# A change to a kernel

A Trainium2 kernel in Tile. Each change is traced through the code before it is run; then its result is given, and at the end why.

## The reference

~~~python
import numpy as np
import jax
import jax.numpy as jnp
def _softmax(x, axis=-1):
    return jax.nn.softmax(x, axis=axis)
def _gelu(x):
    return jax.nn.gelu(x, approximate=True)
def _silu(x):
    return jax.nn.silu(x)
def _sigmoid(x):
    return jax.nn.sigmoid(x)
def _layernorm(x, axis=-1, eps=1e-05):
    m = jnp.mean(x, axis=axis, keepdims=True)
    v = jnp.var(x, axis=axis, keepdims=True)
    return (x - m) / jnp.sqrt(v + eps)
def _scatter_add(tgt, idx, src, axis=0):
    return tgt.at[idx].add(src)
def _segment_sum(src, seg, n):
    return jax.ops.segment_sum(src, seg, n)
kernel_name = 'mk_gnn_ffn_d1_gnn_r32_d85fd0'
def setup_inputs(seed: int=0):
    np.random.seed(seed)
    _w = jnp.asarray
    def _rec_inputs():
        import jax
        import jax.numpy as jnp
        _gk = jax.random.key(seed)
        x = -6.415e-05 + 1 * jax.random.normal(jax.random.fold_in(_gk, 1), (625, 512), jnp.float32)
        _s = jax.random.randint(jax.random.fold_in(_gk, 2), (5000,), 0, 625, jnp.int32)
        _d = jax.random.randint(jax.random.fold_in(_gk, 3), (5000,), 0, 625, jnp.int32)
        _loop = jnp.arange(625, dtype=jnp.int32)
        src = jnp.concatenate([_s, _d, _loop])
        dst = jnp.concatenate([_d, _s, _loop])
        _o = jnp.argsort(dst, stable=True)
        src = src[_o]
        dst = dst[_o]
        edge_type_8 = jax.random.randint(jax.random.fold_in(_gk, 12), (10625,), 0, 8, jnp.int32)
        return (x, src, dst, edge_type_8)
    x, src, dst, edge_type_8 = _rec_inputs()
    def _L0_gnn_setup():
        import jax, jax.numpy as jnp
        import numpy as np
        N = 625
        E = 5000
        D = 512
        R = 8
        key = jax.random.key(seed)
        ks = jax.random.split(key, 8)
        inp = {'input': jax.random.normal(ks[0], (N, D), dtype=jnp.float32), 'heads': jax.random.randint(ks[1], (E,), 0, N), 'tails': jax.random.randint(ks[2], (E,), 0, N), 'rel': jax.random.randint(ks[3], (E,), 0, R), 'W_self': jax.random.normal(ks[4], (D, D), dtype=jnp.float32) * 0.03, 'b_self': jnp.zeros((D,), dtype=jnp.float32), 'W_rel': jax.random.normal(ks[5], (2 * R, D, D), dtype=jnp.float32) * 0.03, 'b_rel': jnp.zeros((2 * R, D), dtype=jnp.float32)}
        return inp
    _L0_gnn_all = _L0_gnn_setup()
    _L0_gnn_in = {k: v for k, v in _L0_gnn_all.items() if k in ('W_self', 'b_self', 'W_rel', 'b_rel')}
    del _L0_gnn_all
    def _L0_ffn_setup():
        import jax, jax.numpy as jnp
        import numpy as np
        B, S, H, E, F, TOP_K = (4, 64, 512, 16, 1024, 2)
        def _moe_forward(inputs, router_w, gate_w, up_w, down_w):
            b, s, h = inputs.shape
            x = inputs.reshape(-1, h)
            T = x.shape[0]
            router_logits = x @ router_w.T
            top_vals, top_idx = jax.lax.top_k(router_logits, TOP_K)
            weights = jax.nn.softmax(top_vals.astype(jnp.float32), axis=-1)
            combine = jnp.zeros((T, router_w.shape[0]), jnp.float32)
            combine = combine.at[jnp.arange(T)[:, None], top_idx].set(weights)
            def step(acc, ew):
                wg, wu, wd, ce = ew
                hid = jax.nn.silu(x @ wg) * (x @ wu)
                y = hid @ wd
                return (acc + ce[:, None] * y, None)
            out0 = jnp.zeros_like(x)
            out, _ = jax.lax.scan(step, out0, (gate_w, up_w, down_w, combine.T))
            return (out.reshape(b, s, h), router_logits, top_idx)
        key = jax.random.key(seed)
        k0, k1, k2, k3, k4 = jax.random.split(key, 5)
        scale = 0.02
        return {'inputs': jax.random.normal(k0, (B, S, H), dtype=jnp.float32), 'router_w': jax.random.normal(k1, (E, H), dtype=jnp.float32) * scale, 'gate_w': jax.random.normal(k2, (E, H, F), dtype=jnp.float32) * scale, 'up_w': jax.random.normal(k3, (E, H, F), dtype=jnp.float32) * scale, 'down_w': jax.random.normal(k4, (E, F, H), dtype=jnp.float32) * scale}
    _L0_ffn_all = _L0_ffn_setup()
    _L0_ffn_in = {k: v for k, v in _L0_ffn_all.items() if k in ('router_w', 'gate_w', 'up_w', 'down_w')}
    del _L0_ffn_all
    return {'x': x, 'src': src, 'dst': dst, 'edge_type_8': edge_type_8, 'L0_gnn_W_self': _L0_gnn_in['W_self'], 'L0_gnn_b_self': _L0_gnn_in['b_self'], 'L0_gnn_W_rel': _L0_gnn_in['W_rel'], 'L0_gnn_b_rel': _L0_gnn_in['b_rel'], 'L0_ffn_router_w': _L0_ffn_in['router_w'], 'L0_ffn_gate_w': _L0_ffn_in['gate_w'], 'L0_ffn_up_w': _L0_ffn_in['up_w'], 'L0_ffn_down_w': _L0_ffn_in['down_w']}
def reference(x, src, dst, edge_type_8, L0_gnn_W_self, L0_gnn_b_self, L0_gnn_W_rel, L0_gnn_b_rel, L0_ffn_router_w, L0_ffn_gate_w, L0_ffn_up_w, L0_ffn_down_w):
    import jax
    import jax.numpy as jnp
    def _L0_gnn_ref(input, heads, tails, rel, W_self, b_self, W_rel, b_rel):
        import jax, jax.numpy as jnp
        import numpy as np
        N = 625
        E = 5000
        D = 512
        R = 8
        h_self = input @ W_self.T + b_self
        H_all = jnp.einsum('rod,nd->rno', W_rel, input) + b_rel[:, None, :]
        msg_to_heads = H_all[rel, tails]
        msg_to_tails = H_all[rel + R, heads]
        agg = jax.ops.segment_sum(msg_to_heads, heads, num_segments=N) + jax.ops.segment_sum(msg_to_tails, tails, num_segments=N)
        return jax.nn.relu(h_self + agg)
    def _L0_ffn_ref(inputs, router_w, gate_w, up_w, down_w):
        import jax, jax.numpy as jnp
        import numpy as np
        B, S, H, E, F, TOP_K = (4, 64, 512, 16, 1024, 2)
        def _moe_forward(inputs, router_w, gate_w, up_w, down_w):
            b, s, h = inputs.shape
            x = inputs.reshape(-1, h)
            T = x.shape[0]
            router_logits = x @ router_w.T
            top_vals, top_idx = jax.lax.top_k(router_logits, TOP_K)
            weights = jax.nn.softmax(top_vals.astype(jnp.float32), axis=-1)
            combine = jnp.zeros((T, router_w.shape[0]), jnp.float32)
            combine = combine.at[jnp.arange(T)[:, None], top_idx].set(weights)
            def step(acc, ew):
                wg, wu, wd, ce = ew
                hid = jax.nn.silu(x @ wg) * (x @ wu)
                y = hid @ wd
                return (acc + ce[:, None] * y, None)
            out0 = jnp.zeros_like(x)
            out, _ = jax.lax.scan(step, out0, (gate_w, up_w, down_w, combine.T))
            return (out.reshape(b, s, h), router_logits, top_idx)
        out, router_logits, selected_experts = _moe_forward(inputs, router_w, gate_w, up_w, down_w)
        return out
    x = x + _L0_gnn_ref(_layernorm(x, axis=-1), src, dst, edge_type_8, L0_gnn_W_self, L0_gnn_b_self, L0_gnn_W_rel, L0_gnn_b_rel)
    x = x + _L0_ffn_ref(_layernorm(x, axis=-1)[None], L0_ffn_router_w, L0_ffn_gate_w, L0_ffn_up_w, L0_ffn_down_w)[0]
    return x
_drawn_inputs = setup_inputs
def setup_inputs(seed=0):
    import zlib
    import numpy as np
    out = dict(_drawn_inputs(seed))
    spreads = {'L0_gnn_b_self': (0.0, 0.334), 'L0_gnn_b_rel': (0.0, 0.1)}
    factors = {'L0_ffn_router_w': 3.696,
     'L0_ffn_gate_w': 3.525,
     'L0_ffn_up_w': 3.447,
     'L0_ffn_down_w': 3.456}
    for name, (base, spread) in spreads.items():
        noise = np.random.default_rng([zlib.crc32(name.encode()), seed]).standard_normal(out[name].shape)
        drawn = base * np.exp(spread * noise) if base else spread * noise
        out[name] = jnp.asarray(drawn.astype(out[name].dtype))
    for name, factor in factors.items():
        out[name] = (out[name] * factor).astype(out[name].dtype)
    return out
~~~

## The kernel

This version passes the check below. Parts that the changes do not touch are left out, as marked.

~~~python
from contextlib import ExitStack, nullcontext
from itertools import chain, islice
import concourse.bass as bass
import concourse.tile as tile
from concourse import mybir
from concourse.bass import ds, ts
from concourse._compat import with_exitstack
F32 = mybir.dt.float32
BF16 = mybir.dt.bfloat16
F16 = mybir.dt.float16
I32 = mybir.dt.int32
U32 = mybir.dt.uint32
# ... lines 13 to 16 left out
P = 128
N = 625
NT = 5
NP = NT * P
E = 10625
EC = 84
EP = EC * P
D = 512
KD = D // P
R = 8
NX = 16
F = 1024
KF = F // P
EPS = 1e-5
STAGES = ((8,), (4, 7, 8))
CAPS = (((18, 18, 18, 18, 16),), ((8, 8, 8, 8, 7), (7, 7, 7, 7, 6), (3, 3, 3, 3, 3)))
NCH = 88
NOSLOT = 120 * P
AHEAD = 20
HP = P // 2
# ... lines 37 to 44 stand in the diff
SG = 6
CG = 4
AWAY = 4096.0
@with_exitstack
def kernel_body(
    ctx: ExitStack,
# ... lines 51 to 63 left out
    out: bass.AP,
):
    nc = tc.nc
    PSUM = bass.MemoryType.PSUM
    dram = ctx.enter_context(tc.tile_pool(name="dram", bufs=1, space=bass.MemoryType.DRAM))
    const = ctx.enter_context(tc.tile_pool(name="const", bufs=1))
# ... lines 70 to 75 stand in the diff
    gnn = ctx.enter_context(ExitStack())
    act = gnn.enter_context(tc.tile_pool(name="act", bufs=1))
    h_tab = [dram.tile([R * NP, D], F32, name=f"h_tab{d}") for d in range(2)]
    hn_rows = dram.tile([NP, D], F32, name="hn_rows")
    xs = act.tile([P, NT, D], F32, name="xs")
# ... lines 81 to 95 left out
    before = const.tile([P, P], BF16, name="before")
    nc.vector.tensor_scalar(before, diff, 0.0, None, op0=ALU.is_gt)
    ones = const.tile([P, P], BF16, name="ones")
# ... lines 99 to 101 left out
    count_f = const.tile([P, P], F32, name="count_f")
# ... lines 103 to 109 left out
    def layernorm(o, xs, tiles, of=None):
# ... lines 111 to 128 left out
        for i, j in enumerate(tiles):
            to, row = o[:, j, :], xs[:, j, :]
            if of:
                to, row = of(to), row.rearrange("p (k q i) -> p k q i", q=NQ, i=Q)
# ... lines 133 to 144 left out
    quarter = ract.tile([P, 1], F32, name="quarter")
# ... lines 146 to 148 left out
    told = ract.tile([P, NT, 2, 5], BF16, name="told")
# ... lines 150 to 155 left out
        token_i[:, NT - 1 :], token_i[:, NT - 1 :], valid, None, op0=ALU.mult
    )
    bits = ract.tile([P, NT], I32, name="bits")
    for q, (what, by) in enumerate(((ALU.logical_shift_right, 3), (ALU.bitwise_and, 7))):
# ... lines 160 to 177 stand in the diff
        wd = pool.tile([P, KF, D], F32, name="wd")
        for t, w in ((wgu[:, :, 0, :], gate_w), (wgu[:, :, 1, :], up_w), (wd, down_w)):
# ... lines 180 to 194 stand in the diff
            load = nc.sync.dma_start(wt, w.rearrange("(k p) o -> p k o", p=P))
            loads.append(load.ins)
            bt = gw.tile([P, D], F32, name="bt")
            nc.sync.dma_start(bt, b[None, :].to_broadcast([P, D]))
            return wt, bt
# ... lines 200 to 206 stand in the diff
                nc.tensor.transpose(pT[:, k, :], xn[:, j, ts(k, P)], ident)
            nc.scalar.copy(xT[:, :, ts(j, P)], pT)
        def linear(wt, j):
            o = pg.tile([P, D], F32, name="o", tag="gu")
            for k in range(KD):
                nc.tensor.matmul(o, xT[:, k, ts(j, P)], wt[:, k, :], start=(k == 0), stop=(k == KD - 1))
# ... lines 213 to 223 left out
        found = [
            (gact.tile([P, NCH], I32, name="rows", tag=f"rows{d}"), gact.tile([P, NCH], F32, name="node", tag=f"node{d}"))
            for d in range(2)
        ]
        def sort(d):
            key, other = (src_i, dst_i) if d == 0 else (dst_i, src_i)
            rows, node = found[d]
# ... lines 231 to 250 left out
            cell = gsort.tile([P, EC], F32, name="cell")
# ... lines 252 to 306 left out
            for g in range(EC // SG):
                cs = ts(g, SG)
                at = gsort.tile([P, SG, P], F16, name="at")
# ... lines 310 to 342 left out
            nc.vector.tensor_scalar(node, got[:, 0, :], 0.0, float(-P), op0=ALU.is_equal, op1=ALU.mult)
            nc.vector.tensor_tensor(node, node, low_i, ALU.add)
        plan = []
        for d in range(2):
            c = 0
            for g, caps in enumerate(CAPS[d]):
# ... lines 349 to 356 stand in the diff
                g = gin.tile([P, D], F32, name="g")
                nc.gpsimd.indirect_dma_start(
# ... lines 359 to 388 stand in the diff
            nc.vector.tensor_tensor(agg[:, ts(j, D)], agg[:, ts(j, D)], m, ALU.add)
        pieces = chain(sort(0), sort(1))
        next(pieces)
        for r in range(R):
            for _ in relation(0, r):
                next(pieces, None)
        for _ in pieces:
            pass
        missed_b = gsort.tile([P, 2], BF16, name="missed_b")
        nc.vector.tensor_copy(missed_b, missed)
        pc = pr.tile([P, 2], F32, name="pc", tag="pT")
        nc.tensor.matmul(pc, ones, missed_b, start=True, stop=True)
# ... lines 401 to 443 stand in the diff
            nc.vector.max(top[:, j, :], lg[:, j, :])
            nc.vector.max_index(idx[:, j, :], top[:, j, :], lg[:, j, :])
            nc.vector.tensor_tensor(
                hot2[:, j],
                (count_f if j < NT - 1 else count_v)[:, None, :NX].to_broadcast([P, 2, NX]),
                idx[:, j, :2, None].to_broadcast([P, 2, NX]),
# ... lines 450 to 455 stand in the diff
        def place_of(j, place):
            own = small.tile([P, 2, NX], F32, name="own")
            nc.vector.tensor_tensor(
                own, hot2[:, j], place[:, j, None, :].to_broadcast([P, 2, NX]), ALU.mult
            )
            own_f = small.tile([P, 2], F32, name="own_f")
            nc.vector.tensor_reduce(own_f, own, AX.X, ALU.add)
# ... lines 463 to 544 stand in the diff
                for k in range(KF):
                    nc.tensor.matmul(y[: n * Q, :], hidT[:, k, :], wd[:, k, :], start=(k == 0), stop=(k == KF - 1))
                rows, width, to = n * Q, D, out
            else:
                for k in range(KF):
                    for h in range(2):
                        nc.tensor.matmul(
                            y[ts(h, HP), : D // 2], hidT[:, k, :], wd[:, k, ts(h, D // 2)],
# ... lines 553 to 564 stand in the diff
            nc.vector.tensor_scalar(row, token, 0.0, AWAY, op0=ALU.is_equal, op1=ALU.mult)
            nc.vector.tensor_tensor(row, row, token, ALU.add)
            nc.vector.tensor_scalar(row, row, -1.0, None, op0=ALU.add)
            return row
        def by_slot(add, row, step, n):
            for g in range(n):
                nc.vector.tensor_copy(
                    add[ts(g, Q), :], row[ts(g, Q), :].rearrange("p (i s) -> p i s", s=step)[:, :, g]
                )
        def summed(who, name):
            n = who.shape[1]
            weight = mact.tile([P, n], F32, name=f"weight{name}")
            nc.vector.tensor_tensor(weight, who[:, :, 0], who[:, :, 1], ALU.add)
            nc.vector.tensor_tensor(weight, weight, who[:, :, 2], ALU.add)
            return weight
        def softmax():
# ... lines 581 to 586 left out
            wt2 = mact.tile([P, NT, 2], F32, name="wt2")
            nc.vector.reciprocal(wt2[:, :, 0], den)
            nc.vector.tensor_tensor(wt2[:, :, 1], ex, wt2[:, :, 0], ALU.mult)
            nc.vector.tensor_scalar(wt2[:, NT - 1], wt2[:, NT - 1], valid, None, op0=ALU.mult)
            nc.vector.tensor_copy(told[:, :, :, 2], wt2)
# ... lines 592 to 602 stand in the diff
        nc.vector.scalar_tensor_tensor(key, place[:, NT, :], float(NX), tie, op0=ALU.mult, op1=ALU.add)
        less = mact.tile([P, NX, NX], F32, name="less")
        nc.vector.tensor_tensor(
            less,
            key[:, None, :].to_broadcast([P, NX, NX]),
            key[:, :, None].to_broadcast([P, NX, NX]),
# ... lines 609 to 613 left out
        nc.vector.tensor_tensor(
# ... lines 615 to 617 left out
            ALU.is_equal,
        )
        nc.vector.tensor_tensor(
            turn, turn, count_f[0:1, None, :NX].to_broadcast([1, NX, NX]), ALU.mult
        )
        whose_f = mact.tile([1, NX], F32, name="whose_f")
# ... lines 624 to 629 stand in the diff
        r3, r4, r5 = RANKS[0], RANKS[0] + RANKS[1], RANKS[0] + RANKS[1] + RANKS[2]
        past = 512.0
        for first, units, a, b in (
# ... lines 633 to 639 stand in the diff
            if a:
                nc.vector.scalar_tensor_tensor(t, rank, float(b), t, op0=ALU.add, op1=ALU.mult)
                nc.vector.tensor_tensor(start, start, t, ALU.add)
            else:
                nc.vector.scalar_tensor_tensor(start, t, float(b), start, op0=ALU.mult, op1=ALU.add)
        nc.vector.tensor_scalar(start, start, float(Q), None, op0=ALU.mult)
        def each(v):
            return v[:, None, :].to_broadcast([P, NT, NX])
        def units_of(place, cap, start):
# ... lines 649 to 666 left out
            for i in range(2):
                nc.vector.tensor_tensor(pick[:, :, i], hot2[:, :, i], slot, ALU.mult)
            slot_f = mact.tile([P, 2 * NT], F32, name="slot_f")
            nc.vector.tensor_reduce(slot_f, pick.rearrange("p j i e -> p (j i) e"), AX.X, ALU.add)
            slot_i = mact.tile([P, 2 * NT], I32, name="slot_i")
            nc.vector.tensor_copy(slot_i, slot_f)
            nc.vector.tensor_scalar(slot_i, slot_i, 5, None, op0=ALU.logical_shift_right)
# ... lines 674 to 679 stand in the diff
            nc.vector.tensor_tensor(
                mine,
                count_f[:, None, :n].to_broadcast([P, 2 * NT, n]),
                unit[:, :, None].to_broadcast([P, 2 * NT, n]),
                ALU.is_equal,
            )
            return mine
        def table(mine, what, pw, name):
            n, m = mine.shape[2], what.shape[3]
            val = mact.tile([P, 2 * NT, n, m], BF16, name=f"val{name}")
            nc.vector.tensor_tensor(
                val,
                mine[:, :, :, None].to_broadcast([P, 2 * NT, n, m]),
                what.rearrange("p j i q -> p (j i) q")[:, :, None, :].to_broadcast([P, 2 * NT, n, m]),
                ALU.mult,
            )
            for c in range(2 * NT):
                mm = nc.tensor.matmul(pw, at[:, c, :], val[:, c], start=(c == 0), stop=(c == 2 * NT - 1))
            return mm.ins
        def rows_to_get(who, name):
# ... lines 700 to 704 left out
            piece = mact.tile([P, n], F32, name=f"piece{name}")
            nc.vector.tensor_scalar(piece, token, float(NQ), quarter, op0=ALU.mult, op1=ALU.add)
            get = mact.tile([P, n], I32, name=f"get{name}")
            nc.vector.tensor_scalar(get, piece, 0.0, None, op0=ALU.max)
# ... lines 709 to 749 stand in the diff
        for n, c, e in ((4, C4, C3), (3, C3, C5 + 3), (2, C5 + 3, NU)):
            adds[n] = mact.tile([P, (e - c) // n], I32, name=f"adds{n}")
            by_slot(adds[n], to_row[:, c:e], n, n)
# ... lines 753 to 769 left out
        rows = []
# ... lines 771 to 774 left out
        for _ in range(ahead):
# ... lines 776 to 778 left out
        for r, c, n in blocks:
            if r != held:
# ... lines 781 to 784 left out
                wgu, wd = load_expert(e)
                held = r
            hidT = hidden(n)
            for g in range(n):
                with tc.issue_after(last_hid):
                    xbT = turned(rows.pop(0))
# ... lines 791 to 793 left out
            if waiting is not None:
                down(*waiting)
            i = (c - first[n]) // n
            waiting = (wd, hidT, n, adds[n][:, i : i + 1])
        down(*waiting)
# ... lines 799 to 814 left out
        def all_again():
            room = wts[0].tile([P, KD, 2, F], F32, name="wgu").rearrange("p k s f -> p (k s f)")
            xs, hn, xT = (room[:, i * NT * D : (i + 1) * NT * D] for i in range(3))
            xs, hn = (t.rearrange("p (j d) -> p j d", j=NT) for t in (xs, hn))
            xT = xT.rearrange("p (k n) -> p k n", k=KD)
            ws = wts[0].tile([P, KF, D], F32, name="wd")
# ... lines 821 to 826 left out
            for j in range(NT):
                pT = pr.tile([P, KD, P], F32, name="pT")
# ... lines 829 to 836 left out
            with tc.For_i(0, EC, 1) as c:
                for d, key, other in ((0, src_i, dst_i), (1, dst_i, src_i)):
# ... lines 839 to 844 left out
                    g = work.tile([P, D], F32, name="ys")
                    nc.gpsimd.indirect_dma_start(
                        out=g, out_offset=None, in_=h_tab[d],
                        in_offset=bass.IndirectOffsetOnAxis(ap=message, axis=0),
                    )
                    for j in range(NT):
                        to = work.tile([P, P], F32, name="xb", bufs=10)
                        nc.vector.tensor_scalar(to, count_f, float(j * P), node, op0=ALU.add, op1=ALU.is_equal)
                        m = py.tile([P, D], F32, name="m", tag="y")
                        nc.tensor.matmul(m, to, g, start=True, stop=True)
                        nc.vector.tensor_tensor(hn[:, j, :], hn[:, j, :], m, ALU.add)
# ... lines 856 to 862 stand in the diff
            none = row("none")
            nc.vector.memset(none, 0.0)
            blocks_past(*units_of(place, none, none))
        with tc.issue_after(last_hid):
            blocks_past(side, ends)
# ... lines 868 to 873 left out
        with loops(n_rest, 1, "0 or 1"):
            with loops(n_again, 1, "0 or 1"):
                all_again()
            with loops(n_more, NOV, "the blocks past each expert's slots, of 2 * 625 pairs") as b:
# ... lines 878 to 881 left out
                wgu, wd = load_expert(e_val)
                pw = py.tile([P, NQ, 5], F32, name="pw", tag="y")
# ... lines 884 to 888 left out
                weight = summed(who[:, :, 2:], "_b")
                add = mact.tile([P, 1], I32, name="add_b")
                by_slot(add, rows_to_add(token, "_b"), NQ, NQ)
                hidT = hidden(NQ)
                for g in range(NQ):
                    o, _ = gate_up(wgu, turned(fetch(get_i[:, g : g + 1])))
                    gated(o, weight[:, g : g + 1], hidT, g)
                down(wd, hidT, NQ, add)
def kernel(x, src, dst, edge_type_8, L0_gnn_W_self, L0_gnn_b_self, L0_gnn_W_rel, L0_gnn_b_rel,
# ... lines 898 to 921 left out
    args = [
        nc.dram_tensor(k, v.shape, mybir.dt.from_np(v.dtype), kind="ExternalInput").ap()
        for k, v in arrays.items()
    ]
    args.append(nc.dram_tensor("out_0", (NP, D), F32, kind="ExternalOutput").ap())
# ... lines 927 to 930 left out
~~~

## The check

Each version is built for the chip and then run in the instruction-level simulator with its race detector on. The run must end, and the outputs must be finite and agree with the reference within bounds. A version can fail by a data race, a semaphore race, a deadlock, NaN or inf, wrong values, a read of memory that it has not written, or a refusal by the build. The simulator fills memory that was never written with NaN and refuses most reads of bytes that still belong to an earlier tile. Tile gives a tile its slot at its first write; tiles of one tag take their slots in the order in which the code first writes them, while other ready work may be reordered; a deadlock over slots is found when the kernel is built. The race detector takes semaphore waits and drains, with what follows from them, as order. Queue order serves between TensorE's matmuls and transposes, except in the row-tile case below; on another engine it does not order a compute instruction's write after an earlier compute instruction's read, whatever the distance. It also counts as data races, when nothing orders them, two engines on one PSUM bank and 32-partition quadrant, reads included; two matmuls from different row tiles of one tiling mode into one bank and quadrant; and two Pool instructions in which different Q7 cores both read or both write the same 16 partitions, the cores being counted from each operand's start partition. A wait on an engine's compute instruction covers its earlier compute instructions. Most reads of SBUF or PSUM bytes last written under another tensor's name are refused, padding included.

## Change 1, to the kernel above

~~~diff
--- before.py
+++ after.py
@@ -37,8 +37,9 @@
 Q = 32
 NQ = P // Q
 HQ = F // NQ
-RANKS = (5, 6, 3, 1)
-ORDER = [14, 0, 11, 1, 12, 2, 13, 3, 5, 6, 7, 4, 8, 9, 10]
+NS, SU, SA = 2, 3, 2
+RANKS = (4, 6, 3, 1)
+ORDER = [13, 0, 10, 1, 11, 2, 12, 4, 5, 3, 6, 7, 8, 9]
 C4, C3, C5, C2 = 0, 4 * RANKS[2], 4 * RANKS[2] + 3 * RANKS[1], 4 * RANKS[2] + 3 * RANKS[1] + 5
 NU = C2 + 2 * RANKS[0]
 NOV = (2 * N) // P + NX
@@ -70,6 +71,7 @@
     small = ctx.enter_context(tc.tile_pool(name="small", bufs=2))
     ract = ctx.enter_context(tc.tile_pool(name="ract", bufs=1))
     wts = [ctx.enter_context(tc.tile_pool(name="wts0", bufs=1))]
+    right = ctx.enter_context(ExitStack())
     pg = ctx.enter_context(tc.tile_pool(name="pg", bufs=4, space=PSUM))
     pr = ctx.enter_context(tc.tile_pool(name="pr", bufs=2, space=PSUM))
     py = ctx.enter_context(tc.tile_pool(name="py", bufs=2, space=PSUM))
@@ -160,18 +162,18 @@
         nc.vector.tensor_scalar(bits, token_i, by, None, op0=what)
         for i in range(2):
             nc.vector.tensor_copy(told[:, :, i, q], bits)
+    step_f = ract.tile([P, SU + 1], F32, name="step_f")
+    nc.vector.tensor_scalar(step_f, count_f[:, : SU + 1], float(Q), None, op0=ALU.mult)
     token_4 = ract.tile([P, NT], F32, name="token_4")
     nc.vector.tensor_scalar(token_4, token_i, float(NQ), None, op0=ALU.mult)
     tie = ract.tile([P, NX], F32, name="tie")
-    nc.vector.tensor_scalar(tie, count_f[:, :NX], 0.0, 65536.0, op0=ALU.is_equal, op1=ALU.mult)
+    nc.vector.tensor_scalar(tie, count_f[:, :NX], float(NS), 65536.0, op0=ALU.is_lt, op1=ALU.mult)
     nc.vector.tensor_tensor(tie, tie, count_f[:, :NX], ALU.add)
-    slot_q = const.tile([P, NQ, NQ, Q], BF16, name="slot_q")
-    nc.vector.tensor_copy(
-        slot_q, count_f.rearrange("p (g t) -> p g t", t=Q)[:, :, None, :].to_broadcast([P, NQ, NQ, Q])
-    )
+    slot_q = const.tile([P, NQ, Q], BF16, name="slot_q")
+    nc.vector.tensor_copy(slot_q, count_f[:, None, :Q].to_broadcast([P, NQ, Q]))
     n_again = const.tile([1, 1], I32, name="n_again")
     early = []
-    def load_expert(e):
+    def load_expert(e, queue=None):
         pool = wts[0]
         wts.append(wts.pop(0))
         wgu = pool.tile([P, KD, 2, F], F32, name="wgu")
@@ -180,15 +182,17 @@
             s = w[e] if isinstance(e, int) else w[ds(e, 1)].rearrange("o k f -> (o k) f")
             behind = tc.issue_after(early.pop(0)) if early else nullcontext()
             with behind:
-                nc.sync.dma_start(t, s.rearrange("(k p) f -> p k f", p=P))
+                (queue or nc.sync).dma_start(t, s.rearrange("(k p) f -> p k f", p=P))
         return wgu, wd
     agg = act.tile([P, NT * D], F32, name="agg")
     with gnn:
-        gw = gnn.enter_context(tc.tile_pool(name="gw", bufs=2))
-        gact = gnn.enter_context(tc.tile_pool(name="gact", bufs=1))
-        gsort = gnn.enter_context(tc.tile_pool(name="gsort", bufs=2))
+        sorting = right.enter_context(ExitStack())
+        gw = sorting.enter_context(tc.tile_pool(name="gw", bufs=2, side="right"))
+        gsort = sorting.enter_context(tc.tile_pool(name="gsort", bufs=2, side="right"))
         goh = gnn.enter_context(tc.tile_pool(name="goh", bufs=3))
-        gin = gnn.enter_context(tc.tile_pool(name="gin", bufs=AHEAD))
+        messages = gnn.enter_context(ExitStack())
+        gact = messages.enter_context(tc.tile_pool(name="gact", bufs=1))
+        gin = messages.enter_context(tc.tile_pool(name="gin", bufs=AHEAD))
         loads = []
         def load_w(w, b):
             wt = gw.tile([P, KD, D], F32, name="wt")
@@ -200,7 +204,7 @@
         ws, bs = load_w(w_self, b_self)
         xn = agg.rearrange("p (j d) -> p j d", j=NT)
         layernorm(xn, xs, range(NT))
-        xT = gact.tile([P, KD, NP], F32, name="xT")
+        xT = gw.tile([P, KD, NP], F32, name="xT", bufs=1)
         for j in range(NT):
             pT = pr.tile([P, KD, P], F32, name="pT")
             for k in range(KD):
@@ -349,8 +353,21 @@
                 for j, cap in enumerate(caps):
                     plan.append((d, STAGES[d][g], c, cap, j))
                     c += cap
-        order = [(d, n, c + i) for d, n, c, cap, _ in plan for i in range(cap)]
-        fetched = []
+        def chunks(p):
+            return [(p[0], p[2] + i) for i in range(p[3])]
+        cell = {(p[0], p[1], p[4]): chunks(p) for p in plan}
+        one, two = STAGES[1][:2]
+        own_cells = [(j, cell[0, R, j]) for j in range(NT)] + [(j, cell[1, one, j]) for j in range(NT - 2)]
+        own_cells.append((0, cell[1, two, 0]))
+        early_of = [[], cell[1, two, 1], cell[1, two, 2]] + [cell[1, one, j] + cell[1, two, j] for j in (3, 4)]
+        late = [cell[1, R, j] for j in range(NT)]
+        relations_of = {(d, c): n for d, n, c0, cap, _ in plan for c in range(c0, c0 + cap)}
+        e3, e4 = early_of[3:]
+        order = [dc for _, cs in own_cells for dc in cs] + early_of[1] + early_of[2] + e3[:2]
+        order += late[0] + e3[2:5] + late[1] + e3[5:10] + late[2] + e3[10:] + late[3] + e4 + late[4]
+        order = [(d, relations_of[d, c], c) for d, c in order]
+        assert len(set(order)) == 2 * NCH
+        fetched = {}
         def gather(count):
             for _ in range(count):
                 d, n, c = order.pop(0)
@@ -359,30 +376,33 @@
                     out=g, out_offset=None, in_=h_tab[d][: n * NP, :],
                     in_offset=bass.IndirectOffsetOnAxis(ap=found[d][0][:, c : c + 1], axis=0),
                 )
-                fetched.append(g)
-        places = {}
-        def collect(cells, pool, tag, done, last=False):
-            for d, _, c0, cap, j in cells:
+                fetched[d, c] = g
+        def collect(cells, pool, tag, done, onto=False):
+            for j, chunks in cells:
                 m = pool.tile([P, D], F32, name="m", tag=tag)
-                if last:
+                if onto:
                     nc.tensor.matmul(m, ident, agg[:, ts(j, D)], start=True, stop=False)
-                for c in range(c0, c0 + cap):
-                    if not fetched:
+                places = []
+                for i, (d, c) in enumerate(chunks):
+                    while (d, c) not in fetched:
                         gather(1)
-                    if (d, c // CG) not in places:
+                    if not places:
+                        n = 1
+                        while n < CG and chunks[i + n : i + n + 1] == [(d, c + n)]:
+                            n += 1
                         to = goh.tile([P, CG, P], F32, name="to")
                         nc.vector.tensor_tensor(
-                            to,
-                            count_f[:, None, :].to_broadcast([P, CG, P]),
-                            found[d][1][:, c // CG * CG : c // CG * CG + CG, None].to_broadcast([P, CG, P]),
+                            to[:, :n],
+                            count_f[:, None, :].to_broadcast([P, n, P]),
+                            found[d][1][:, c : c + n, None].to_broadcast([P, n, P]),
                             ALU.is_equal,
                         )
-                        places[d, c // CG] = to
+                        places = [to[:, k, :] for k in range(n)]
                     nc.tensor.matmul(
-                        m, places[d, c // CG][:, c % CG, :], fetched.pop(0),
-                        start=(c == c0 and not last), stop=(c == c0 + cap - 1),
+                        m, places.pop(0), fetched.pop((d, c)),
+                        start=(i == 0 and not onto), stop=(i == len(chunks) - 1),
                     )
-                    if c == c0 + cap - 1:
+                    if i == len(chunks) - 1:
                         done(j, m)
                     yield
         def added(j, m):
@@ -401,43 +421,50 @@
         again = gsort.tile([1, 1], F32, name="again")
         nc.vector.tensor_reduce(again, pc[0:1, :], AX.X, ALU.max)
         nc.vector.tensor_scalar(n_again, again, 1.0, None, op0=ALU.min)
-        cells = collect(plan[: 3 * NT], py, "y", added)
+        cells = collect(own_cells, py, "y", added)
         def among(relations, n):
             tiles = chain.from_iterable(relation(1, r) for r in relations)
             n_tiles = len(relations) * NT
             for i, _ in enumerate(tiles):
                 for _ in islice(cells, (i + 1) * n // n_tiles - i * n // n_tiles):
                     pass
-        of = [sum(CAPS[0][0]), sum(CAPS[1][0]), sum(CAPS[1][1])]
-        among(range(STAGES[1][0]), of[0] - 8)
-        among(range(STAGES[1][0], STAGES[1][1]), 8 + of[1] - 9)
-        among(range(STAGES[1][1], R), 9 + 20)
+        of = [sum(CAPS[0][0]), sum(CAPS[1][0][:-2]), CAPS[1][1][0]]
+        among(range(one), of[0] - 8)
+        among(range(one, two), 8 + of[1] - 9)
+        among(range(two, R), 9 + of[2])
+        for _ in cells:
+            pass
         early.extend(loads[2:5])
         weights0 = load_expert(0)
-        for _ in cells:
-            pass
+        sorting.close()
+        wts.insert(0, right.enter_context(tc.tile_pool(name="wts1", bufs=1, side="right")))
         hn = agg.rearrange("p (j d) -> p j d", j=NT)
         lg = ract.tile([P, NT, NX], F32, name="lg")
         top = ract.tile([P, NT, 8], F32, name="top")
         idx = ract.tile([P, NT, 8], U32, name="idx")
         hot2 = ract.tile([P, NT, 2, NX], F32, name="hot2")
         mask = ract.tile([P, NT, NX], BF16, name="mask")
-        at0 = ract.tile([P, NT, NQ, P], BF16, name="at0")
-        tok0 = ract.tile([P, NT], F16, name="tok0")
+        mine0 = ract.tile([P, 2 * NT, SU, NS], BF16, name="mine0")
+        tok0 = ract.tile([P, 2 * NT, SU, NS], F16, name="tok0")
+        get0 = ract.tile([P, SU, NS], I32, name="get0")
+        token0 = ract.tile([P, SU, NS], F32, name="token0")
         at = ract.tile([P, 2 * NT, P], BF16, name="at")
-        place = py.tile([P, NT + 1, NX], F32, name="place", tag="y")
+        place = py.tile([P, NT + 2, NX], F32, name="place", tag="y")
+        pw0 = py.tile([P, SU, NS], F32, name="pw0", tag="y")
         def finish(j, m, xs=xs, hn=hn):
             nc.vector.scalar_tensor_tensor(xs[:, j, :], m, 0.0, xs[:, j, :], op0=ALU.max, op1=ALU.add)
             layernorm(hn, xs, [j], parts)
             nc.scalar.dma_start(hn_rows[ts(j, P), :], hn[:, j, :])
             nc.scalar.dma_start(out[ts(j, P), :], xs[:, j, :])
-        def route(j, hn, place, goh):
+        def across(j, hn, goh):
             pT = pr.tile([P, KD, P], F32, name="pT")
             for k in range(KD):
                 nc.tensor.transpose(pT[:, k, :], hn[:, j, ts(k, P)], ident)
             hT = goh.tile([P, KD, P], F32, name="hT", bufs=2)
             nc.scalar.copy(hT, pT)
-            pl = pg.tile([P, NX], F32, name="pl", tag="gu")
+            return hT
+        def route(j, hT):
+            pl = pr.tile([P, NX], F32, name="pl", tag="pT")
             for k in range(KD):
                 nc.tensor.matmul(pl, hT[:, k, :], rw[:, k, :], start=(k == 0), stop=(k == KD - 1))
             nc.vector.tensor_copy(lg[:, j, :], pl)
@@ -450,6 +477,7 @@
                 ALU.is_equal,
             )
             nc.vector.tensor_tensor(mask[:, j], hot2[:, j, 0], hot2[:, j, 1], ALU.add)
+        def placed(j, place):
             for i in range(j):
                 nc.tensor.matmul(place[:, j, :], ones, mask[:, i, :], start=(i == 0), stop=False)
             nc.tensor.matmul(place[:, j, :], before, mask[:, j, :], start=(j == 0), stop=True)
@@ -463,82 +491,87 @@
             own_i = small.tile([P, 2], I32, name="own_i")
             nc.vector.tensor_copy(own_i, own_f)
             nc.vector.tensor_scalar(own_i, own_i, Q - 1, None, op0=ALU.bitwise_and)
-            nc.vector.tensor_copy(own_f, own_i)
+            in_unit = small.tile([P, 2], F32, name="in_unit")
+            nc.vector.tensor_copy(in_unit, own_i)
             nc.vector.tensor_tensor(
                 at[:, 2 * j : 2 * j + 2, :],
-                slot_q[:, 0].rearrange("p q t -> p (q t)")[:, None, :].to_broadcast([P, 2, P]),
-                own_f[:, :, None].to_broadcast([P, 2, P]),
+                slot_q.rearrange("p q t -> p (q t)")[:, None, :].to_broadcast([P, 2, P]),
+                in_unit[:, :, None].to_broadcast([P, 2, P]),
                 ALU.is_equal,
             )
-        def for_first(j):
-            nc.vector.tensor_scalar(
-                at0[:, j], slot_q.rearrange("p g q t -> p g (q t)"), place[:, j, 0:1], None, op0=ALU.is_equal
-            )
-            nc.vector.tensor_tensor(tok0[:, j : j + 1], token_4[:, j : j + 1], mask[:, j, 0:1], ALU.mult)
+            return own_f
+        def fixed(j, own_f):
+            past = small.tile([P, 2, SU + 1], F32, name="past")
+            nc.vector.tensor_tensor(
+                past,
+                own_f[:, :, None].to_broadcast([P, 2, SU + 1]),
+                step_f[:, None, :].to_broadcast([P, 2, SU + 1]),
+                ALU.is_ge,
+            )
+            nc.vector.tensor_tensor(past[:, :, :SU], past[:, :, :SU], past[:, :, 1:], ALU.subtract)
+            pairs = slice(2 * j, 2 * j + 2)
+            nc.vector.tensor_tensor(
+                mine0[:, pairs],
+                past[:, :, :SU, None].to_broadcast([P, 2, SU, NS]),
+                hot2[:, j, :, None, :NS].to_broadcast([P, 2, SU, NS]),
+                ALU.mult,
+            )
+            nc.vector.tensor_scalar(tok0[:, pairs], mine0[:, pairs], token_4[:, j : j + 1], None, op0=ALU.mult)
+        def told_first(j):
+            a = SA if j == NT - 1 else 0
+            for c in (2 * j, 2 * j + 1):
+                nc.tensor.matmul(
+                    pw0[:, a:, :], at[:, c, :], tok0[:, c, a:, :],
+                    start=(c == 0), stop=(c >= 2 * NT - 3),
+                )
+        def get_first(units, tiles):
+            nc.vector.tensor_scalar(get0[:, units], pw0[:, units], quarter, 0.0, op0=ALU.add, op1=ALU.max)
+            for s in range(NS):
+                for g in range(SU)[units]:
+                    nc.gpsimd.indirect_dma_start(
+                        out=xb0[:, g, s, :], out_offset=None, in_=hn_quarters[: tiles * P * NQ],
+                        in_offset=bass.IndirectOffsetOnAxis(ap=get0[:, g, s : s + 1], axis=0),
+                    )
+        def shift_first(place):
+            nc.vector.tensor_tensor(
+                place[:, NT - 1 : NT + 1, :NS], place[:, NT - 1 : NT + 1, :NS],
+                unused[:, None, :].to_broadcast([P, 2, NS]), ALU.subtract,
+            )
         def pairs_of_all(place):
             for i in range(NT):
                 nc.tensor.matmul(place[:, NT, :], ones, mask[:, i, :], start=(i == 0), stop=(i == NT - 1))
-        for j in range(NT + 1):
-            if j < NT:
-                for _ in collect(plan[3 * NT + j : 3 * NT + j + 1], pg, "gu", finish, last=True):
-                    pass
-            if j > 0:
-                route(j - 1, hn, place, goh)
-                for_first(j - 1)
-            if 0 < j < NT:
-                place_of(j - 1, place)
-        pairs_of_all(place)
-        pw0 = pg.tile([P, NQ], F32, name="pw0", tag="gu")
-        for g in range(NQ):
-            for j in range(NT):
-                nc.tensor.matmul(
-                    pw0[:, g : g + 1], at0[:, j, g, :], tok0[:, j : j + 1],
-                    start=(j == 0), stop=(j == NT - 1),
-                )
-        get0 = ract.tile([P, NQ], I32, name="get0")
-        nc.vector.tensor_scalar(get0, pw0, quarter, 0.0, op0=ALU.add, op1=ALU.max)
-        token0 = ract.tile([P, NQ], F32, name="token0")
-        nc.vector.tensor_scalar(token0, pw0, 1.0 / NQ, None, op0=ALU.mult)
-        place_of(NT - 1, place)
-    with ExitStack() as moe:
-        wts.insert(0, moe.enter_context(tc.tile_pool(name="wts1", bufs=1)))
-        wts.insert(1, moe.enter_context(tc.tile_pool(name="wts2", bufs=1)))
-        work = moe.enter_context(tc.tile_pool(name="work", bufs=2))
-        mact = moe.enter_context(tc.tile_pool(name="mact", bufs=1))
-        hn_quarters = hn_rows.rearrange("n (q d) -> (n q) d", q=NQ)
-        def fetch(get):
-            xb = work.tile([P, P], F32, name="xb", bufs=10)
-            nc.gpsimd.indirect_dma_start(
-                out=xb, out_offset=None, in_=hn_quarters,
-                in_offset=bass.IndirectOffsetOnAxis(ap=get, axis=0),
-            )
-            return xb
-        xb0 = [fetch(get0[:, g : g + 1]) for g in range(NQ)]
-        def turned(xb):
-            xbT = work.tile([P, KD, Q], F32, name="xbT", bufs=4)
+        def turned(xb, xbT=None):
+            if xbT is None:
+                xbT = work.tile([P, KD, Q], F32, name="xbT", bufs=4)
             nc.vector.transpose(xbT, xb.rearrange("p (k t) -> p k t", t=Q))
             return xbT
         def gate_up(wgu, xbT):
             o = pg.tile([P, D], F32, name="o", tag="gu")
             for k in range(KD):
-                for c in range(NQ):
-                    last = nc.tensor.matmul(
-                        o[ts(c, Q), :].rearrange("p (s m i) -> p s m i", s=2, i=Q),
-                        xbT[:, k, :],
-                        wgu[:, k].rearrange("p s (m c i) -> p s m c i", c=NQ, i=Q)[:, :, :, c, :],
-                        start=(k == 0), stop=(k == KD - 1),
-                    )
-            return o, last.ins
+                last = gate_up_of(k, o, wgu, xbT)
+            return o, last
+        def gate_up_of(k, o, wgu, xbT):
+            for c in range(NQ):
+                last = nc.tensor.matmul(
+                    o[ts(c, Q), :].rearrange("p (s m i) -> p s m i", s=2, i=Q),
+                    xbT[:, k, :],
+                    wgu[:, k].rearrange("p s (m c i) -> p s m c i", c=NQ, i=Q)[:, :, :, c, :],
+                    start=(k == 0), stop=(k == KD - 1),
+                )
+            return last.ins
         def gated(o, weight, hidT, g):
             sil = work.tile([P, HQ], F32, name="sil")
             nc.scalar.activation(sil, o[:, :HQ], AF.Silu)
             hid = work.tile([P, HQ], F32, name="hid")
-            nc.vector.scalar_tensor_tensor(hid, sil, weight, o[:, HQ:], op0=ALU.mult, op1=ALU.mult)
+            if weight is None:
+                nc.vector.tensor_tensor(hid, sil, o[:, HQ:], ALU.mult)
+            else:
+                nc.vector.scalar_tensor_tensor(hid, sil, weight, o[:, HQ:], op0=ALU.mult, op1=ALU.mult)
             return nc.vector.transpose(hidT[:, :, ts(g, Q)], hid.rearrange("p (m t) -> p m t", t=Q)).ins
         def hidden(n):
             t = work.tile([P, KF, P], F32, name="hidT", bufs=3)
             return t if n == NQ else t.rearrange("p k t -> p (k t)")[:, : KF * n * Q].rearrange("p (k t) -> p k t", k=KF)
-        def down(wd, hidT, n, add):
+        def down(wd, hidT, n, add, weight=None):
             y = py.tile([P, D], F32, name="y")
             ys = work.tile([P, D], F32, name="ys")
             if n > 2:
@@ -553,12 +586,97 @@
                             start=(k == 0), stop=(k == KF - 1),
                         )
                 rows, width, to = P, D // 2, out.rearrange("n (h d) -> (n h) d", h=2)
-            nc.scalar.copy(ys[:rows, :width], y[:rows, :width])
+            if weight is None:
+                nc.scalar.copy(ys[:rows, :width], y[:rows, :width])
+            else:
+                nc.scalar.mul(ys[:rows, :width], y[:rows, :width], weight[:rows])
             nc.gpsimd.indirect_dma_start(
                 out=to, in_=ys[:rows, :width], in_offset=None,
                 out_offset=bass.IndirectOffsetOnAxis(ap=add[:rows], axis=0),
                 bounds_check=NP * D // width - 1, oob_is_err=False, compute_op=ALU.add,
             )
+        hn_quarters = hn_rows.rearrange("n (q d) -> (n q) d", q=NQ)
+        xb0 = ract.tile([P, SU, NS, P], F32, name="xb0")
+        unused = ract.tile([P, NS], F32, name="unused")
+        adding = [collect([(j, early_of[j] + late[j])], pg, "gu", finish, onto=True) for j in range(NT)]
+        def add(j, n):
+            for _ in islice(adding[j], n):
+                pass
+        def rest(j):
+            hT = across(j, hn, goh)
+            yield
+            route(j, hT)
+            yield
+            placed(j, place)
+            yield
+            fixed(j, place_of(j, place))
+            told_first(j)
+            yield
+        tiles = [rest(j) for j in range(NT)]
+        add(1, 7)
+        add(2, 7)
+        add(0, 3)
+        add(3, 2)
+        weights = [weights0, load_expert(1, nc.scalar)]
+        add(3, 3)
+        for j, of in enumerate(((3, 3), (3, 3), (4, 4))):
+            next(tiles[j])
+            add(j + 1, 3)
+            next(tiles[j])
+            add(of[0], 3)
+            next(tiles[j])
+            add(of[1], (2, 1, 1)[j])
+            next(tiles[j])
+        for n in (2, 2, 1):
+            next(tiles[3])
+            add(4, n)
+        next(tiles[3])
+        get_first(slice(0, SA), NT - 1)
+        def begun(e, g, xbT=None):
+            o = pg.tile([P, D], F32, name="o", tag="gu")
+            return o, weights[e][0], turned(xb0[:, g, e, :], xbT)
+        xbT0 = ract.tile([P, 2, KD, Q], F32, name="xbT0")
+        add(4, 6)
+        o00, o01 = (begun(0, g, xbT0[:, g]) for g in range(2))
+        add(4, 1)
+        messages.close()
+        work = right.enter_context(tc.tile_pool(name="work", bufs=2, side="right"))
+        mact = right.enter_context(tc.tile_pool(name="mact", bufs=1, side="right"))
+        for i in range(NT - 1):
+            nc.tensor.matmul(place[:, NT + 1, :NS], ones, mask[:, i, :NS], start=(i == 0), stop=(i == NT - 2))
+        nc.vector.tensor_scalar(
+            unused, place[:, NT + 1, :NS], float(SA * Q), float(SA * Q), op0=ALU.min, op1=ALU.subtract
+        )
+        hidT0 = [hidden(SU) for _ in range(NS)]
+        def steps(ks, o):
+            for k in ks:
+                last = gate_up_of(k, *o)
+            return last
+        steps(range(KD), o00)
+        next(tiles[4])
+    with ExitStack() as moe:
+        wts.insert(0, moe.enter_context(tc.tile_pool(name="wts2", bufs=1)))
+        steps((0, 1), o01)
+        gated(o00[0], None, hidT0[0], 0)
+        next(tiles[4])
+        steps((2, 3), o01)
+        o10, o11 = begun(1, 0), begun(1, 1)
+        next(tiles[4])
+        pairs_of_all(place)
+        shift_first(place)
+        steps((0, 1), o10)
+        next(tiles[4])
+        get_first(slice(SA, SU), NT)
+        steps((2, 3), o10)
+        steps(range(KD), o11)
+        gated(o01[0], None, hidT0[0], 1)
+        def fetch(get):
+            xb = work.tile([P, P], F32, name="xb", bufs=10)
+            nc.gpsimd.indirect_dma_start(
+                out=xb, out_offset=None, in_=hn_quarters,
+                in_offset=bass.IndirectOffsetOnAxis(ap=get, axis=0),
+            )
+            return xb
         def rows_to_add(token, name):
             n = token.shape[1]
             row = mact.tile([P, n], F32, name=f"row{name}")
@@ -592,11 +710,6 @@
             nc.vector.tensor_tensor(wt2, wt2, told[:, :, :, 2], ALU.subtract)
             nc.vector.tensor_copy(told[:, :, :, 3], wt2)
             nc.vector.tensor_tensor(told[:, :, :, 4], wt2, told[:, :, :, 3], ALU.subtract)
-        wgu, wd = weights0
-        o0 = []
-        for g in range(NQ - 1):
-            o0.append(gate_up(wgu, turned(xb0[g])))
-        hidT0 = hidden(NQ)
         def row(name):
             return mact.tile([P, NX], F32, name=name)
         key = row("key")
@@ -624,6 +737,7 @@
         nc.vector.tensor_reduce(whose_f, turn, AX.X, ALU.add)
         whose = mact.tile([1, NX], I32, name="whose")
         nc.vector.tensor_copy(whose, whose_f)
+        gated(o10[0], None, hidT0[1], 0)
         cap, start, t = row("cap"), row("start"), row("t")
         nc.vector.tensor_scalar(start, rank, 2.0, float(C2), op0=ALU.mult, op1=ALU.add)
         nc.vector.memset(cap, 2.0 * Q)
@@ -633,7 +747,7 @@
             (r3, 1, 1.0, C3 - 3 * r3 - C2),
             (r4, 1, 1.0, C4 - 4 * r4 - C3 + 3 * r3),
             (r5, 1, 0.0, C5 - C4 - 4 * (r5 - r4)),
-            (NX - 1, -1, 0.0, past),
+            (NX - NS, SU - 5, 0.0, past),
         ):
             nc.vector.tensor_scalar(t, rank, float(first), None, op0=ALU.is_ge)
             nc.vector.scalar_tensor_tensor(cap, t, float(units * Q), cap, op0=ALU.mult, op1=ALU.add)
@@ -674,6 +788,10 @@
             side = mact.tile([P, 2 * NT], F32, name="side")
             nc.vector.tensor_copy(side, slot_i)
             return side, ends
+        gated(o11[0], None, hidT0[1], 1)
+        o02, o12 = begun(0, 2), begun(1, 2)
+        steps(range(KD), o02)
+        last = steps(range(KD), o12)
         side, ends = units_of(place, cap, start)
         def of_units(unit, n, name):
             mine = mact.tile([P, 2 * NT, n], BF16, name=f"mine{name}")
@@ -709,41 +827,33 @@
             return token, get
         mine = of_units(side, NU, "")
         pw = py.tile([P, NU, 2], F32, name="pw", tag="y")
-        with tc.issue_after(o0[1][1]):
-            made = table(mine, told[:, :, :, :2], pw, "_t")
-        with tc.issue_after(made):
-            o0.append(gate_up(wgu, turned(xb0[NQ - 1])))
+        with tc.issue_after(last):
+            table(mine, told[:, :, :, :2], pw, "_t")
         who = mact.tile([P, NU, 2], F32, name="who")
         nc.vector.tensor_copy(who, pw)
         token, get_i = rows_to_get(who, "")
         softmax()
-        val0 = mact.tile([P, NT, 2, 3], BF16, name="val0")
-        nc.vector.tensor_tensor(
-            val0, told[:, :, :, 2:], hot2[:, :, :, 0:1].to_broadcast([P, NT, 2, 3]), ALU.mult
-        )
-        nc.vector.tensor_tensor(val0[:, :, 0, :], val0[:, :, 0, :], val0[:, :, 1, :], ALU.add)
-        pv0 = pr.tile([P, NQ, 3], F32, name="pv0", tag="pT")
-        with tc.issue_after(o0[-1][1]):
-            for g in range(NQ):
-                for j in range(NT):
-                    nc.tensor.matmul(
-                        pv0[:, g, :], at0[:, j, g, :], val0[:, j, 0, :],
-                        start=(j == 0), stop=(j == NT - 1),
-                    )
-        who0 = mact.tile([P, NQ, 3], F32, name="who0")
+        gated(o02[0], None, hidT0[0], 2)
+        last_hid = gated(o12[0], None, hidT0[1], 2)
+        pv0 = pr.tile([P, SU * NS, 3], F32, name="pv0", tag="pT")
+        table(mine0.rearrange("p c g s -> p c (g s)"), told[:, :, :, 2:], pv0, "_0")
+        who0 = mact.tile([P, SU * NS, 3], F32, name="who0")
         nc.vector.tensor_copy(who0, pv0)
-        weight0 = summed(who0, 0)
-        for g in range(NQ):
-            last_hid = gated(o0[g][0], weight0[:, g : g + 1], hidT0, g)
+        nc.vector.tensor_scalar(token0, pw0, 1.0 / NQ, None, op0=ALU.mult)
+        weight0 = summed(who0, "_0").rearrange("p (g s) -> p g s", s=NS)
+        row0 = rows_to_add(token0.rearrange("p g s -> p (g s)"), "_0").rearrange("p (g s) -> p g s", s=NS)
+        add0 = mact.tile([P, NS], I32, name="add0")
+        by0 = mact.tile([P, NS], F32, name="by0")
+        for g in range(SU):
+            nc.vector.tensor_copy(add0[ts(g, Q), :], row0[ts(g, Q), g, :])
+            nc.vector.tensor_copy(by0[ts(g, Q), :], weight0[ts(g, Q), g, :])
         pw_w = pr.tile([P, NU, 3], F32, name="pw_w", tag="pT")
-        with tc.issue_after(o0[-1][1]):
-            table(mine, told[:, :, :, 2:], pw_w, "_w")
+        table(mine, told[:, :, :, 2:], pw_w, "_w")
         who_w = mact.tile([P, NU, 3], F32, name="who_w")
         nc.vector.tensor_copy(who_w, pw_w)
         weight = summed(who_w, "")
-        add0 = mact.tile([P, 1], I32, name="add0")
-        by_slot(add0, rows_to_add(token0, 0), NQ, NQ)
-        down(wd, hidT0, NQ, add0)
+        for e in range(NS):
+            down(weights[e][1], hidT0[e], SU, add0[:, e : e + 1], by0[:, e : e + 1])
         to_row = rows_to_add(token, "")
         nc.vector.tensor_scalar(to_row[:, C5 + 3 :], to_row[:, C5 + 3 :], 2.0, half, op0=ALU.mult, op1=ALU.add)
         adds = {}
@@ -856,7 +966,8 @@
             place = py.tile([P, NT + 1, NX], F32, name="place", tag="y")
             for j in range(NT):
                 finish(j, hn[:, j, :], xs, hn)
-                route(j, hn, place, work)
+                route(j, across(j, hn, work))
+                placed(j, place)
                 place_of(j, place)
             pairs_of_all(place)
             softmax()
~~~

### Trace

**Step 1. Hunks.**
- Constants: NS, SU, SA = 2, 3, 2; new RANKS and ORDER.
- `right` stack; `step_f`; `tie`; smaller `slot_q`; `load_expert` gains a queue.
- `gw`, `gsort` go to the right side under `sorting`; `gact`, `gin` go under `messages`; `xT` moves to `gw`.
- `collect` takes explicit chunk lists; `order` is rebuilt; `fetched` becomes a dictionary.
- `place` has NT + 2 rows; `pw0` takes the second slot of tag "y"; `route` is split into `across`, `route`, `placed`; `fixed`, `told_first`, `get_first`, `shift_first` are new.
- The loop over the tiles becomes `adding` generators stepped by hand through `add(j, n)`, and `tiles` stepped with `next`.
- Experts 0 and 1 run early (`o00` to `o12`); `down` takes a weight; the table tail is rewritten; `all_again` follows the split.

**Step 2. `order` and the chunk lists.** `one, two = STAGES[1][:2]` gives 4 and 7. The caps for d = 1 are (8,8,8,8,7), (7,7,7,7,6), (3,3,3,3,3).
- `early_of[1]` has 7 chunks and `early_of[2]` has 7.
- `early_of[3]` has 8 + 7 = 15 and `early_of[4]` has 7 + 6 = 13.
- Each `late[j]` has 3.
- `own_cells` holds 88 + 24 + 7 = 119.

The sum is 119 + 7 + 7 + 15 + 13 + 15 = 176 = 2 * NCH, so the assert holds. Each chunk appears in `order`, so `gather` cannot pop an empty list for a listed chunk.

**Step 3. `places` in `collect`.** Do the one-hot places match their chunks? The run length n grows while `chunks[i + n : i + n + 1] == [(d, c + n)]`, up to CG = 4. A list of 7 gives runs of 4 and 3. For tile 1, the chunks of `early_of[1]` are followed by its late chunks, which are not adjacent to them, so a new run begins. One place is popped per chunk, and `to[:, :n]` covers what is read. This closes.

**Step 4. PSUM slots of tag "gu".** First writes come in the order m1, m2, m0, m3, which fills the four slots. m0 has only `late[0]`, 3 chunks, so `add(0, 3)` completes it: `done(j, m)` stands before `yield`, and the third item therefore includes the finish. m4 can take that slot. No cycle appears here.

**Step 5. Do the `add` calls exhaust every generator?** `islice(adding[j], n)` advances exactly n chunks. The lengths needed are 3, 10, 10, 18 and 16 for tiles 0 to 4.
- Tile 0: `add(0, 3)`, 3 of 3.
- Tile 1: `add(1, 7)`, then in the loop at j = 0 `add(j + 1, 3)`: 10 of 10.
- Tile 2: `add(2, 7)`, then at j = 1 `add(2, 3)`: 10 of 10.
- Tile 4: at j = 2 `add(of[0], 3)` with of[0] = 4, then `add(4, 1)`; then 2, 2, 1; then 6; then 1. The sum is 16 of 16.
- Tile 3: `add(3, 2)` makes 2 and `add(3, 3)` makes 5. At j = 0, `add(of[0], 3)` makes 8 and `add(of[1], 2)` makes 10. At j = 1, 3 makes 13 and `(2, 1, 1)[1]` = 1 makes 14. At j = 2, `add(j + 1, 3)` makes 17. No later printed call names tile 3. The sum is 17 of 18.

The order list agrees that one is missing: `e3[10:]` has five chunks between `late[2]` and `late[3]`, but j = 1 takes 3 + 1 = 4.

**Step 6. What the missing chunk leaves undone.** For tile 3 the guard `if i == len(chunks) - 1` needs i = 17, and the generator stops after i = 16. So `finish(3, m)` is never called. Its lines `nc.scalar.dma_start(hn_rows[ts(j, P), :], ...)` and `nc.scalar.dma_start(out[ts(j, P), :], ...)` never run for j = 3. Rows 384 to 511 of `hn_rows` and of `out` are written nowhere else before use in the printed lines; `all_again` is conditional and later.

The last chunk of `late[3]` is still gathered, because e4's chunks follow it in `order`. It stays in `fetched` without a reader, which holds no slot against a later tile, its only accessor being the gather. The PSUM group of m3 never gets its stop, but that holds no slot either. A hang therefore does not follow.

**Step 7. Who reads the rows?** `next(tiles[3])` runs `across(3, hn, goh)`. `hn` is a view of `agg`, whose tile 3 was written by `added` from `cell[0, R, 3]`, so this read is of written, finite bytes, though not a layernorm. `route(3)` picks two experts per token from them. `told_first(3)` then puts tile 3 tokens of experts 0 and 1 into `pw0`. `get_first(slice(0, SA), NT - 1)` gathers from `hn_quarters[: 4 * P * NQ]`, which covers rows 384 to 511. With 2 of 16 experts per token, 128 tokens give about 16 to each expert, and the first two units hold 64 slots, so some of these indices point at rows 384 to 511. Those rows of `hn_rows` were never stored. `xb0` is their destination, and `turned`, `gate_up_of` and `gated` work on what it holds. The other experts' `fetch` would read them as well, and `down` accumulates onto unwritten `out` rows.

**Step 8. `pw0` flags.** c = 0 starts over all of [SU, NS], and c = 1 to 7 add. j = 4 adds only `pw0[:, 2:]`, with c = 8 and 9 not starting. The PSUM page of the Trainium skill says that a matmul without `first_mm` adds where the bit is set, and those columns' bits are set by c = 0. The read of units 0 and 1 lies between, and Tile orders it by bank. By that page this is sound on the chip.

**Step 9. Tag "y" and `get_first` operands.** `place` and `pw0` hold both slots. `pw` is written after `units_of(place, ...)`, and the first `y` of `down` after `token0` has read `pw0`; no cycle. The indirect gathers read SBUF indices and DRAM, never PSUM, and the Vector engine reads `pw0` as its only PSUM tensor input. Legal.

**Step 10. Weighing.** The certain fault is tile 3 finishing one chunk short. Nothing in the build looks at it. The first consequence expected in the run is the gather of `hn_rows` rows that were never written; NaN on the way and missing `out` rows are its sequel. The forecast is a read of unwritten memory, with NaN as the nearest other label.

Verdict before the run: it reads memory that it has not written, or goes out of bounds (chance of passing: 3 in 100).

### Result

The version produced NaN or inf.

~~~text
NonfiniteError: hn_rows_83 has 9728 nan elements, 59.375% of the runs that the gather moves
~~~

## Why change 1 failed

Another version passed the same check. Against the failing version:

~~~diff
--- before.py
+++ after.py
@@ -363,8 +363,8 @@
         late = [cell[1, R, j] for j in range(NT)]
         relations_of = {(d, c): n for d, n, c0, cap, _ in plan for c in range(c0, c0 + cap)}
         e3, e4 = early_of[3:]
-        order = [dc for _, cs in own_cells for dc in cs] + early_of[1] + early_of[2] + e3[:2]
-        order += late[0] + e3[2:5] + late[1] + e3[5:10] + late[2] + e3[10:] + late[3] + e4 + late[4]
+        order = [dc for _, cs in own_cells for dc in cs] + early_of[1] + early_of[2] + e3[:3]
+        order += late[0] + e3[3:6] + late[1] + e3[6:11] + late[2] + e3[11:] + late[3] + e4 + late[4]
         order = [(d, relations_of[d, c], c) for d, c in order]
         assert len(set(order)) == 2 * NCH
         fetched = {}
@@ -517,12 +517,10 @@
                 ALU.mult,
             )
             nc.vector.tensor_scalar(tok0[:, pairs], mine0[:, pairs], token_4[:, j : j + 1], None, op0=ALU.mult)
-        def told_first(j):
-            a = SA if j == NT - 1 else 0
-            for c in (2 * j, 2 * j + 1):
+        def told_first(units, pairs, all):
+            for c in range(*pairs):
                 nc.tensor.matmul(
-                    pw0[:, a:, :], at[:, c, :], tok0[:, c, a:, :],
-                    start=(c == 0), stop=(c >= 2 * NT - 3),
+                    pw0[:, units, :], at[:, c, :], tok0[:, c, units, :], start=(c == 0), stop=(c == all - 1)
                 )
         def get_first(units, tiles):
             nc.vector.tensor_scalar(get0[:, units], pw0[:, units], quarter, 0.0, op0=ALU.add, op1=ALU.max)
@@ -610,13 +608,16 @@
             placed(j, place)
             yield
             fixed(j, place_of(j, place))
-            told_first(j)
+            if j < NT - 1:
+                told_first(slice(0, SA), (2 * j, 2 * j + 2), 2 * NT - 2)
+            else:
+                told_first(slice(SA, SU), (2 * j, 2 * j + 2), 2 * NT)
             yield
         tiles = [rest(j) for j in range(NT)]
         add(1, 7)
         add(2, 7)
         add(0, 3)
-        add(3, 2)
+        add(3, 3)
         weights = [weights0, load_expert(1, nc.scalar)]
         add(3, 3)
         for j, of in enumerate(((3, 3), (3, 3), (4, 4))):
@@ -632,6 +633,7 @@
             add(4, n)
         next(tiles[3])
         get_first(slice(0, SA), NT - 1)
+        told_first(slice(SA, SU), (0, 2 * NT - 2), 2 * NT)
         def begun(e, g, xbT=None):
             o = pg.tile([P, D], F32, name="o", tag="gu")
             return o, weights[e][0], turned(xb0[:, g, e, :], xbT)
~~~

The rule comes from the code: `finish(j, m)` runs only when a tile's generator reaches its last chunk, and `islice(adding[j], n)` advances exactly n chunks. Tile 3 has 8 + 7 + 3 = 18 chunks. The calls that name it take 2 + 3 before the loop, 3 + 2 at j = 0, 3 + 1 at j = 1 and 3 at j = 2, which is 17. The guard `if i == len(chunks) - 1` is therefore not met for tile 3. Its `nc.scalar.dma_start(hn_rows[ts(j, P), :], hn[:, j, :])` is not issued, and `hn_rows` rows 384 to 511 stay unwritten.

`get_first(slice(0, SA), NT - 1)` admits those rows to the gather, and the simulator's fill shows as NaN. One gather moves 128 runs of 128 elements, 16384 in all; 9728 is 76 runs, or 19 of 32 slots at four quarters each. By the printed code every other tile reaches its last chunk and stores its rows, so these are tile 3's rows; which gather it was is not said, since the message names only `hn_rows`.

The repair's `add(3, 3)` in place of `add(3, 2)` gives 18, so `finish` runs. That is a cure; the repair also shifts `order` to match and rewrites `told_first`, neither of which stores to `hn_rows`. A chip would be harmed by the code's own logic (not run): the gather would take whatever DRAM held, tile 3 would be routed on rows without layernorm, and `out` would lack its base rows.

The trace in hindsight. The trace reached the real cause, but its forecast was not the outcome reported: it ranked a refused read of unwritten memory first. Step 5 decided the case; its 17 of 18 recounts correctly, as do 10 of 10 for tiles 1 and 2 and 16 of 16 for tile 4.

Step 10 is false in "NaN on the way and missing `out` rows are its sequel": the message reports NaN at the gather of `hn_rows` itself, 9728 elements. Step 7 called the affected tokens rightly, and the 76 NaN runs fit it.

Step 7's "finite bytes" for `agg` tile 3 rests partly on left-out lines of the relation code. The result does not settle step 8, since the run ended at the gather and the passing version rewrites `told_first`. The message comes from the run, so the build found no deadlock over slots, as steps 4 and 9 said. The trace named no second fault.

To carry over. When a loop is replaced by generators advanced in hand-counted pieces, add up the pieces for each generator and compare with its length, above all where its final item carries the store that later gathers read.
